# A change to a kernel

A Trainium2 kernel in Tile. Each change is traced through the code before it is run; then its result is given, and at the end why.

## The kernel

This version passes the check below.

~~~python
import math
from contextlib import ExitStack
import concourse.bass as bass
import concourse.tile as tile
from concourse import mybir
from concourse.masks import make_identity
from concourse._compat import with_exitstack
F32 = mybir.dt.float32
AF = mybir.ActivationFunctionType
ALU = mybir.AluOpType
AX = mybir.AxisListType
P = 128
EPS = 1e-5
def in_program_order(tc):
    last = {}
    for i in tc.nc.cur_bb.bb.instructions:
        if i.engine in last:
            tc.add_manual_dep(
                i,
                last[i.engine],
                mybir.DependencyInfo(mybir.DependencyClass.NoSync, mybir.DependencyReason.DATA),
                reason="program order",
            )
        last[i.engine] = i.name
@with_exitstack
def tile_xattn(
    ctx: ExitStack,
    tc: tile.TileContext,
    x: bass.AP,
    ctx_768: bass.AP,
    w_text: bass.AP,
    b_text: bass.AP,
    w_audio: bass.AP,
    b_audio: bass.AP,
    w_out: bass.AP,
    b_out: bass.AP,
    g1: bass.AP,
    beta1: bass.AP,
    g2: bass.AP,
    beta2: bass.AP,
    g_out: bass.AP,
    beta_out: bass.AP,
    out: bass.AP,
):
    nc = tc.nc
    B, L, D = x.shape
    S, DA = ctx_768.shape[1:]
    H = w_text.shape[1]
    ND, NA, NH = D // P, DA // P, H // P
    T = 4
    NG = L // (T * P)
    scale = 1.0 / math.sqrt(H)
    const = ctx.enter_context(tc.tile_pool(name="const", bufs=1))
    prep = ctx.enter_context(tc.tile_pool(name="prep", bufs=1))
    batch = ctx.enter_context(tc.tile_pool(name="batch", bufs=1))
    xio = ctx.enter_context(tc.tile_pool(name="xio", bufs=5))
    xqs = ctx.enter_context(tc.tile_pool(name="xqs", bufs=2))
    scrap = ctx.enter_context(tc.tile_pool(name="scrap", bufs=1))
    soft = ctx.enter_context(tc.tile_pool(name="soft", bufs=4))
    work = ctx.enter_context(tc.tile_pool(name="work", bufs=3))
    zs = ctx.enter_context(tc.tile_pool(name="zs", bufs=13))
    small = ctx.enter_context(tc.tile_pool(name="small", bufs=10))
    ps1 = ctx.enter_context(tc.tile_pool(name="ps1", bufs=1, space=bass.MemoryType.PSUM))
    ps2 = ctx.enter_context(tc.tile_pool(name="ps2", bufs=2, space=bass.MemoryType.PSUM))
    def bank(tag, name):
        return (ps2 if tag == "h" else ps1).tile([P, 4, P], F32, tag=tag, name=name)
    R = 32
    Q = P // R
    S1 = S + 1
    Y0 = P - S1
    YD = P
    def ypair(name):
        return ps2.tile([P, 8 * P], F32, tag="y", name=name)
    def load(name, shape, src):
        t = const.tile(shape, F32, name=name)
        nc.sync.dma_start(out=t, in_=src)
        return t
    cad = ctx_768.rearrange("b s d -> (b s) d")
    ca = {0: [load("ca0", [S, DA], cad[:S])]}
    wc = xqs.tile([P, ND, T, P], F32, tag="xq", name="wc").rearrange("p k t c -> p k (t c)")
    wcd = w_text.rearrange("(k p) h -> p k h", p=P)
    nc.sync.dma_start(out=wc[:, :2], in_=wcd[:, :2])
    nc.sync.dma_start(out=wc[:, 2:], in_=wcd[:, 2:])
    wa = load("wa", [P, NA, H], w_audio.rearrange("(k p) h -> p k h", p=P))
    ba = load("ba", [P, H], b_audio.partition_broadcast(P))
    vec_rows = const.tile([3 * NH, P], F32, name="vec_rows")
    for i, v in enumerate((g1, g2, beta2)):
        nc.sync.dma_start(
            out=vec_rows[i * NH : (i + 1) * NH, :], in_=v.rearrange("(j p) -> j p", p=P)
        )
    bc = load("bc", [P, H], b_text.partition_broadcast(P))
    groups = [(b, g) for b in range(B) for g in range(NG)]
    xs, xq = {}, {}
    def load_x(i):
        if i < len(groups):
            b, g = groups[i]
            t = xio.tile([P, T, D], F32, tag="x", name=f"x_{i}")
            nc.sync.dma_start(
                out=t,
                in_=x[b, g * T * P : (g + 1) * T * P, :].rearrange("(t p) d -> p t d", p=P),
            )
            xs[i] = t
    def spread_x(i):
        if i < len(groups):
            t = xqs.tile([P, Q, T, P], F32, tag="xq", name=f"xq_{i}")
            for a in range(Q):
                src = xs[i][a * R : (a + 1) * R].rearrange("j t (k q i) -> j q (t k) i", q=Q, i=R)
                for q in range(Q):
                    nc.sync.dma_start(
                        out=t[q * R : (q + 1) * R, a].rearrange("j t (k i) -> j (t k) i", i=R),
                        in_=src[:, q],
                    )
            xq[i] = t
    load_x(0)
    be1 = load("be1", [P, H], beta1.partition_broadcast(P))
    wo = load("wo", [P, NH, H], w_out.rearrange("(k p) h -> p k h", p=P))
    bo = load("bo", [P, H], b_out.partition_broadcast(P))
    spread_x(0)
    load_x(1)
    ca[1] = [
        load(f"ca{r}", [min(P, B * S - r), DA], cad[r : min(r + P, B * S)]) for r in range(S, B * S, P)
    ]
    go = load("go", [P, H], g_out.partition_broadcast(P))
    beo = load("beo", [P, H], beta_out.partition_broadcast(P))
    spread_x(1)
    ident = const.tile([P, P], F32, name="ident")
    make_identity(nc, ident)
    mhalf = const.tile([P, T], F32, name="mhalf")
    nc.gpsimd.memset(mhalf, -0.5)
    warm = const.tile([P, T], F32, name="warm")
    nc.scalar.activation(warm, mhalf, AF.Exp)
    pw = [ypair(f"wct_ps_{i}") for i in range(2)]
    def keep_warm(n):
        for i in range(n):
            nc.tensor.transpose(pw[1][:, (i % 4) * P : (i % 4 + 1) * P], ident, ident)
    def rsqrt(dst, v):
        nc.gpsimd.tensor_tensor(dst, v, mhalf[: v.shape[0], : v.shape[1]], ALU.pow)
    wct = const.tile([P, NH, D], F32, name="wct")
    bct = const.tile([P, NH, P], F32, name="bct")
    be1t = const.tile([P, NH, P], F32, name="be1t")
    vec = const.tile([P, 3 * NH], F32, name="vec")
    mu = [const.tile([P, ND, S1 + D], F32, name=f"mu_{i}") for i in range(2)]
    made, later = {}, {}
    def flat(t):
        return t.rearrange("p k q -> p (k q)")
    def prepare(batches, last_columns):
        b0, nb = batches[0], len(batches)
        in_slots = not last_columns
        N = nb * S
        N1 = N + last_columns
        blocks = [slice(r, min(r + P, N)) for r in range(0, N, P)]
        va, kn, mvs, krs = [], [], [], []
        def keyed_tile(name, chunks, n):
            t = prep.tile([P, chunks * (B - 1) * S], F32, name=f"{name}_{b0}", tag=name)
            return t[:, : chunks * n].rearrange("p (k n) -> p k n", n=n)
        cat = keyed_tile("cat", NA, N)
        vat = keyed_tile("vat", NH, N)
        kt = keyed_tile("kt", NH, N)
        kg = keyed_tile("kg", NH, N1)
        def turned_rows(rows, src, tag):
            n = rows.stop - rows.start
            pt = bank("prep" if in_slots or tag == "vat" else "et", f"{tag}_ps_{b0}_{rows.start}")
            for k in range(src.shape[1] // P):
                nc.tensor.transpose(
                    pt[:, k, :n], src[:n, k * P : (k + 1) * P], ident[:n, :n]
                )
            return pt[:, : src.shape[1] // P, :n]
        def product(rows, keys, weights, tag, m):
            n = rows.stop - rows.start
            pv = flat(bank("prep" if in_slots else "h", f"{tag}_ps_{b0}_{rows.start}"))
            for k in range(m):
                nc.tensor.matmul(
                    pv[:n, :],
                    lhsT=keys[:, k, rows],
                    rhs=weights[:, k, :],
                    start=(k == 0),
                    stop=(k == m - 1),
                )
            return pv[:n, :]
        for i, rows in enumerate(blocks):
            pt = turned_rows(rows, ca[b0][i], "cat")
            yield
            nc.scalar.copy(cat[:, :, rows], pt)
        yield
        def statistics(i, pv):
            n = pv.shape[0]
            va.append(prep.tile([P, H], F32, name=f"va_{b0}_{i}", tag=f"va{i}"))
            nc.vector.tensor_tensor(va[i][:n], pv, ba[:n], ALU.add)
            st = prep.tile([P, 6], F32, name=f"kst_{b0}_{i}", tag=f"kst{i}")
            nc.vector.bn_stats(st[:n], va[i][:n])
            mvs.append(prep.tile([P, 2], F32, name=f"kmv_{b0}_{i}", tag=f"kmv{i}"))
            nc.vector.bn_aggr(mvs[i][:n], st[:n])
            krs.append(prep.tile([P, 1], F32, name=f"kr_{b0}_{i}", tag=f"kr{i}"))
            nc.vector.tensor_scalar_add(krs[i][:n], mvs[i][:n, 1:2], EPS)
            rsqrt(krs[i][:n], krs[i][:n])
        def normed(i, n):
            kn.append(prep.tile([P, H], F32, name=f"kn_{b0}_{i}", tag=f"kn{i}"))
            nc.vector.tensor_scalar(
                kn[i][:n], va[i][:n], mvs[i][:n, 0:1], krs[i][:n], ALU.subtract, ALU.mult
            )
        for i, rows in enumerate(blocks):
            pv = product(rows, cat, wa, "va", NA)
            yield
            if i:
                normed(i - 1, P)
            statistics(i, pv)
        yield
        normed(len(blocks) - 1, pv.shape[0])
        for i, rows in enumerate(blocks):
            pt = turned_rows(rows, va[i], "vat")
            yield
            nc.scalar.copy(vat[:, :, rows], pt)
            pt = turned_rows(rows, kn[i], "kt")
            yield
            if last_columns:
                nc.vector.tensor_copy(kg[:, :, N:N1], bct[:, :, 0:1])
            for j in range(NH):
                nc.scalar.activation(
                    kt[:, j, rows],
                    pt[:, j, :],
                    AF.Identity,
                    scale=vec[:, NH + j : NH + j + 1],
                    bias=vec[:, 2 * NH + j : 2 * NH + j + 1],
                )
                nc.vector.tensor_scalar(
                    kg[:, j, rows], kt[:, j, rows], vec[:, j : j + 1], None, ALU.mult
                )
        yield
        per = min(ND, 4 * P // N1)
        for k0 in range(0, ND, per):
            pm = flat(bank("prep" if in_slots else "h", f"m_ps_{b0}_{k0}"))
            for k in range(k0, min(k0 + per, ND)):
                c = (k - k0) * N1
                for j in range(NH):
                    nc.tensor.matmul(
                        pm[:, c : c + N1],
                        lhsT=wct[:, j, k * P : (k + 1) * P],
                        rhs=kg[:, j, :],
                        start=(j == 0),
                        stop=(j == NH - 1),
                    )
            yield
            ks = slice(k0, min(k0 + per, ND))
            pm = pm[:, : per * N1].rearrange("p (k n) -> p k n", n=N1)
            for i, b in enumerate(batches):
                if b > 1:
                    later[b] = later.get(b) or batch.tile([P, ND, S], F32, name=f"m_{b}", tag=f"m{b}")
                m = later[b] if b > 1 else mu[b][:, :, :S]
                nc.scalar.copy(m[:, ks, :], pm[:, :, i * S : (i + 1) * S])
            if last_columns:
                nc.scalar.mul(mu[b0][:, ks, S:S1], pm[:, :, N:N1], 2.0)
        uws = [batch.tile([P, 2, S1], F32, name=f"uw_{b}", tag=f"uw{b}") for b in batches]
        vws = [batch.tile([P, H], F32, name=f"vw_{b0}_{i}", tag=f"vw{b0}_{i}") for i in range(len(blocks))]
        pu = flat(bank("prep", f"uw_ps_{b0}"))
        for i, (rows, keys, n) in enumerate(((bct, kg, N1), (be1t, kt, N))):
            for j in range(NH):
                nc.tensor.matmul(
                    pu[:, i * N1 : i * N1 + n],
                    lhsT=rows[:, j, :],
                    rhs=keys[:, j, :],
                    start=(j == 0),
                    stop=(j == NH - 1),
                )
        if nb == 1:
            by_batch = [vws[0][:S]]
        else:
            by_batch = [vws[0][:S]] + [
                batch.tile([S, H], F32, name=f"vw_{b}", tag=f"vwb{b}") for b in batches[1:]
            ]
        for b, uw, vw in zip(batches, uws, by_batch):
            made[b] = mu[b % 2], uw, vw
        yield
        for i, uw in enumerate(uws):
            for v in range(2):
                nc.vector.tensor_copy(uw[:, v, :S], pu[:, v * N1 + i * S : v * N1 + (i + 1) * S])
        if last_columns:
            nc.vector.tensor_scalar_add(uws[0][:, 0, S:], pu[:, N:N1], H * EPS)
        else:
            for uw in uws:
                nc.vector.tensor_copy(uw[:, 0, S:], made[0][1][:, 0, S:])
        for i, rows in enumerate(blocks):
            pv = product(rows, vat, wo, "vw", NH)
            yield
            nc.vector.tensor_tensor(vws[i][: pv.shape[0]], pv, bo[: pv.shape[0]], ALU.add)
        if nb > 1:
            for i, vw in list(enumerate(by_batch))[1:]:
                lo, hi = i * S, (i + 1) * S
                for r, rows in enumerate(blocks):
                    a, z = max(lo, rows.start), min(hi, rows.stop)
                    if a < z:
                        nc.sync.dma_start(
                            out=vw[a - lo : z - lo], in_=vws[r][a - rows.start : z - rows.start]
                        )
    NT = len(groups) * T
    turned = {}
    def turn(n):
        i, t = divmod(n, T)
        if n < NT:
            xt = work.tile([P, ND, P], F32, name=f"xt_{n}", tag="xt")
            nc.vector.transpose(
                xt.rearrange("p k (a j) -> p a k j", j=R),
                xq[i][:, :, t].rearrange("p a (k i) -> p a k i", i=R),
            )
            turned[n] = xt
    END = NT - 12
    CATCH_UP = (56, 58, 60, 62)
    NORMS = [1, 1, 1, 2] * 3
    batches, start = [], 0
    for size in [T] * (END // T) + [2] * 4 + [1] * 4:
        batches.append(range(start, start + size))
        start += size
    batch_of = {n: tiles for tiles in batches for n in tiles}
    def by_vector(n):
        return n % T == T - 1 or n >= NT - 2
    def applies(n):
        return 2 if n >= NT or n in CATCH_UP else 1
    def norms(n):
        if n < END:
            return bool(to_norm) and to_norm[0] % T == n % T
        return NORMS[n - END] if n - END < len(NORMS) else 2
    ys, state, kept = {}, {}, []
    class Batch:
        def __init__(self, tiles):
            f, self.tiles, self.m = tiles[0], tiles, len(tiles)
            self.uw, self.vw = made[groups[f // T][0]][1:]
            self.w = kept[0][:, groups[f // T][0], :S] if kept else self.uw[:, 1, :S]
            self.e = soft.tile([P, T, S1], F32, name=f"e_{f}", tag="e")
            def columns(name):
                return small.tile([P, T], F32, name=f"{name}_{f}", tag=name)
            self.ss, self.rs, self.mx, self.inv = map(columns, ("ss", "rs", "mx", "inv"))
            self.sz, self.sq, self.ro, self.nm = map(columns, ("sz", "sq", "ro", "nm"))
            self.z = {}
    def of(n):
        tiles = batch_of[n]
        f = tiles[0]
        if f not in state:
            state[f] = Batch(tiles)
        return state[f], slice(n - f, n - f + 1)
    def project(n, due):
        mub = made[groups[n // T][0]][0]
        xt = turned.pop(n)
        y = ypair(f"y_{n}")
        for k in reversed(range(ND)):
            w = S1 + min(k + 1, ND - 1) * P
            nc.tensor.matmul(
                y[:, Y0 : Y0 + w],
                lhsT=xt[:, k, :],
                rhs=mub[:, k, :w],
                start=(k == ND - 1),
                stop=(k == 0),
            )
            if k == ND - 1:
                nc.tensor.matmul(
                    y[:, Y0 + w : Y0 + w + P],
                    lhsT=xt[:, k, :],
                    rhs=mub[:, k, w : w + P],
                    start=True,
                    stop=True,
                )
                for s in due:
                    turn_weights(s, 0, s.m)
        ys[n] = y
    def score(n):
        i, t = divmod(n, T)
        y = ys.pop(n)
        s, c = of(n)
        e = s.e[:, n - s.tiles[0], :]
        nc.vector.tensor_tensor(e, y[:, Y0:YD], s.uw[:, 0, :], ALU.add)
        junk = scrap.tile([P, D], F32, name=f"junk_{n}", tag="junk")
        nc.vector.tensor_tensor_reduce(
            out=junk,
            in0=y[:, YD : YD + D],
            in1=xs[i][:, t, :],
            scale=1.0,
            scalar=e[:, S:S1],
            op0=ALU.mult,
            op1=ALU.add,
            accum_out=s.ss[:, c],
        )
    def row_scale(s):
        rs = s.rs[:, : s.m]
        nc.gpsimd.tensor_scalar(rs, s.ss[:, : s.m], H * EPS, None, ALU.max)
        rsqrt(rs, rs)
    def scale_scores(s):
        for q in range(s.m):
            e = s.e[:, q, :S]
            nc.vector.scalar_tensor_tensor(
                e, e, s.rs[:, q : q + 1], s.w, ALU.mult, ALU.add
            )
        nc.vector.tensor_reduce(s.mx[:, : s.m], s.e[:, : s.m, :S], AX.X, ALU.max, negate=True)
    def exponential(s):
        for q in range(s.m):
            c = slice(q, q + 1)
            e = s.e[:, q, :S]
            nc.scalar.activation(e, e, AF.Exp, bias=s.mx[:, c], accum_out=s.inv[:, c])
    def turn_weights(s, a, z):
        f = s.tiles[0]
        if a == 0:
            s.et = soft.tile([S, T, P], F32, name=f"et_{f}", tag="et")
        pe = bank("et", f"et_ps_{f}_{a}")
        for q in range(a, z):
            nc.tensor.transpose(pe[:S, q, :], s.e[:, q, :S], ident)
        nc.scalar.copy(s.et[:, a:z, :], pe[:S, a:z, :])
    def apply(n):
        s, c = of(n)
        s.h = getattr(s, "h", {})
        s.h[n] = flat(bank("h", f"h_{n}"))
        nc.tensor.matmul(
            s.h[n], lhsT=s.et[:, n - s.tiles[0], :], rhs=s.vw, start=True, stop=True
        )
    def residual(n):
        i, t = divmod(n, T)
        s, c = of(n)
        if n == s.tiles[0]:
            nc.vector.reciprocal(s.inv[:, : s.m], s.inv[:, : s.m])
        z = s.z[n] = zs.tile([P, H], F32, name=f"z_{n}", tag="z")
        nc.vector.scalar_tensor_tensor(
            z, s.h.pop(n), s.inv[:, c], xs[i][:, t, :], ALU.mult, ALU.add, accum_out=s.sz[:, c]
        )
    def squares(n):
        s, c = of(n)
        junk = scrap.tile([P, H], F32, name=f"sqj_{n}", tag="sqj")
        nc.scalar.activation(
            junk, s.z[n], AF.Square, bias=s.sz[:, c], scale=-float(H), accum_out=s.sq[:, c]
        )
    def deviations(n):
        s, c = of(n)
        m = s.m
        nc.scalar.mul(s.nm[:, :m], s.sz[:, :m], -1.0 / H)
        nc.gpsimd.tensor_scalar(
            s.ro[:, :m], s.sq[:, :m], float(H) ** -3, EPS, ALU.mult, ALU.add
        )
        rsqrt(s.ro[:, :m], s.ro[:, :m])
    def store(n):
        rows = out.rearrange("b l d -> (b l) d")
        nc.sync.dma_start(out=rows[n * P : (n + 1) * P, :], in_=of(n)[0].z[n])
    def norm_on_vector(n):
        s, c = of(n)
        z = s.z[n]
        nc.vector.scalar_tensor_tensor(z, z, s.nm[:, c], go, ALU.add, ALU.mult)
        nc.vector.scalar_tensor_tensor(z, z, s.ro[:, c], beo, ALU.mult, ALU.add)
        store(n)
    def norm_shift(s):
        f = s.tiles[0]
        s.no = small.tile([P, T], F32, name=f"no_{f}", tag="no")
        nc.vector.tensor_tensor(s.no[:, : s.m], s.nm[:, : s.m], s.ro[:, : s.m], ALU.mult)
    def norm_elsewhere(n):
        s, c = of(n)
        z = s.z[n]
        if not hasattr(s, "no"):
            norm_shift(s)
        nc.scalar.activation(z, z, AF.Identity, bias=s.no[:, c], scale=s.ro[:, c])
        yield
        nc.gpsimd.tensor_tensor(z, z, go, ALU.mult)
        nc.gpsimd.tensor_tensor(z, z, beo, ALU.add)
        store(n)
        yield
    steps = prepare([0], 1)
    keep_warm(12)
    next(steps)
    keep_warm(24)
    next(steps)
    next(steps)
    nmean = const.tile([P, ND], F32, name="nmean")
    for k in range(ND):
        nc.vector.tensor_reduce(nmean[:, k : k + 1], wc[:, k, :], AX.X, ALU.add)
        nc.vector.tensor_scalar_mul(nmean[:, k : k + 1], nmean[:, k : k + 1], -1.0 / H)
        if k % 2:
            nc.scalar.activation(
                wc[:, k, :], wc[:, k, :], AF.Identity, bias=nmean[:, k : k + 1], scale=1.0
            )
        else:
            nc.vector.tensor_scalar(wc[:, k, :], wc[:, k, :], nmean[:, k : k + 1], None, ALU.add)
    for j in range(NH):
        pt = pw[j % 2][:, (j // 2) * D : (j // 2 + 1) * D]
        for k in range(ND):
            nc.tensor.transpose(
                pt[:, k * P : (k + 1) * P], wc[:, k, j * P : (j + 1) * P], ident
            )
        if j == 1:
            next(steps)
        (nc.vector.tensor_copy if j % 2 else nc.scalar.copy)(wct[:, j, :], pt)
    pt = bank("h", "vec_ps")
    nc.tensor.transpose(pt[:, 0, : 3 * NH], vec_rows, ident[: 3 * NH, : 3 * NH])
    nc.vector.tensor_copy(vec, pt[:, 0, : 3 * NH])
    bmean = const.tile([P, 1], F32, name="bmean")
    nc.vector.tensor_reduce(bmean, bc, AX.X, ALU.add)
    nc.vector.tensor_scalar_mul(bmean, bmean, 1.0 / H)
    nc.vector.tensor_scalar(bc, bc, bmean, None, ALU.subtract)
    next(steps)
    pg = [ypair(f"g_ps_{i}") for i in range(2)]
    def gram(k):
        n = (k + 1) * P
        p = pg[k % 2][:, (k // 2) * D : (k // 2) * D + n]
        for j in range(NH):
            nc.tensor.matmul(
                p,
                lhsT=wct[:, j, k * P : (k + 1) * P],
                rhs=wct[:, j, :n],
                start=(j == 0),
                stop=(j == NH - 1),
            )
        u = mu[0][:, k, S1 : S1 + n]
        if k:
            nc.scalar.mul(u[:, : n - P], p[:, : n - P], 2.0)
        nc.vector.tensor_copy(u[:, n - P :], p[:, n - P :])
        nc.gpsimd.tensor_copy(mu[1][:, k, S1 : S1 + n], u)
    for k in range(ND - 1):
        gram(k)
    next(steps)
    for src, dst, f in ((bc, bct, 1.0), (be1, be1t, scale)):
        pt = bank("h", "rows_ps")
        for j in range(NH):
            nc.tensor.transpose(pt[:, j, :], src[:, j * P : (j + 1) * P], ident)
        nc.scalar.mul(dst, pt, f)
    next(steps)
    gram(ND - 1)
    turn(0)
    turn(1)
    next(steps)
    next(steps)
    at = {tiles[-1]: tiles for tiles in batches}
    to_apply, applied, to_norm, on_vector = [], [], [], []
    W_KEPT = 20
    def keep_w():
        kept.append(bank("prep", "w_ps"))
        for b in range(B):
            nc.scalar.copy(kept[0][:, b, :S], made[b][1][:, 1, :S])
    def ended(n, short):
        tiles = at.get(n, ())
        return [state[tiles[0]]] if tiles and (len(tiles) < T) == short else []
    n = 0
    while n < NT or applied or to_apply or to_norm or on_vector or n < NT + 3:
        i, t = divmod(n, T)
        if n < NT:
            b, g = groups[i]
            if t == 0:
                load_x(i + 2)
            if t == 2:
                spread_x(i + 2)
            if n == 2:
                steps = prepare(list(range(1, B)), 0)
                nc.gpsimd.tensor_copy(mu[1][:, :, S:S1], mu[0][:, :, S:S1])
            if t == 1 and g == 1 and b + 1 in later:
                nc.gpsimd.tensor_copy(mu[(b + 1) % 2][:, :, :S], later[b + 1])
        if n < NT:
            project(n, ended(n - 2, True))
        else:
            for s in ended(n - 2, True):
                turn_weights(s, 0, s.m)
        for s in ended(n - 2, True):
            to_apply += s.tiles
        if 0 < n <= NT:
            score(n - 1)
        ready = to_norm[: norms(n)]
        del to_norm[: len(ready)]
        elsewhere = [q for q in ready if not by_vector(q)]
        on_vector += [q for q in ready if by_vector(q)]
        elsewhere = [norm_elsewhere(q) for q in elsewhere]
        for p in elsewhere:
            next(p)
        scored = ended(n - 1, True) + ended(n - 1, False)
        for s in scored:
            row_scale(s)
        for p in elsewhere:
            next(p)
        if n == W_KEPT:
            keep_w()
        else:
            next(steps, None)
        turn(n + 2)
        for q in applied:
            residual(q)
        for s in scored:
            scale_scores(s)
        past, applied = applied, to_apply[: applies(n)]
        del to_apply[: len(applied)]
        for q in applied:
            apply(q)
        for s in ended(n - 2, False):
            turn_weights(s, 0, T // 2)
            to_apply += s.tiles[: T // 2]
        for s in ended(n - 3, False):
            turn_weights(s, T // 2, T)
            to_apply += s.tiles[T // 2 :]
        for q in past:
            squares(q)
        for s in scored:
            exponential(s)
        for q in past:
            if q == batch_of[q][-1]:
                deviations(q)
                to_norm.extend(batch_of[q])
        for q in on_vector[: 1 if n < NT else 2]:
            norm_on_vector(q)
            on_vector.remove(q)
        n += 1
    in_program_order(tc)
_INS = ["x", "ctx_768"] + [
    "L0_xattn_" + n
    for n in (
        "W_text", "b_text", "W_audio", "b_audio", "W_out", "b_out",
        "g1", "beta1", "g2", "beta2", "g_out", "beta_out",
    )
]
_OUTS = [((4, 2048, 512), "float32")]
def kernel(**inputs):
    import numpy as _np
    import concourse.bacc as _bacc
    import concourse.tile as _tile
    from concourse import mybir as _mybir
    from concourse.bass_utils import run_bass_kernel_spmd as _run
    nc = _bacc.Bacc("TRN2", target_bir_lowering=False, num_devices=1)
    arrays, args = {}, []
    for name in _INS:
        a = _np.ascontiguousarray(inputs[name])
        arrays[f"in_{name}_dram"] = a
        args.append(nc.dram_tensor(f"in_{name}_dram", a.shape, _mybir.dt.from_np(a.dtype), kind="ExternalInput").ap())
    for i, (shape, dtype) in enumerate(_OUTS):
        dt = _mybir.dt.from_np(_np.dtype(dtype))
        args.append(nc.dram_tensor(f"out_{i}_dram", shape, dt, kind="ExternalOutput").ap())
    with _tile.TileContext(nc) as tc:
        tile_xattn(tc, *args)
    r = _run(nc, [arrays], core_ids=[0])
    got = tuple(r.results[0][f"out_{i}_dram"] for i in range(len(_OUTS)))
    return got[0]
~~~

## The check

Each version is built for the chip and then run in the instruction-level simulator with its race detector on. The run must end, and the outputs must be finite and agree with the reference within bounds. A version can fail by a data race, a semaphore race, a deadlock, NaN or inf, wrong values, a read of memory that it has not written, or a refusal by the build. The simulator fills memory that was never written with NaN and refuses most reads of bytes that still belong to an earlier tile. Tile gives a tile its slot at its first write; tiles of one tag take their slots in the order in which the code first writes them, while other ready work may be reordered; a deadlock over slots is found when the kernel is built. The race detector takes semaphore waits and drains, with what follows from them, as order. Queue order serves between TensorE's matmuls and transposes, except in the row-tile case below; on another engine it does not order a compute instruction's write after an earlier compute instruction's read, whatever the distance. It also counts as data races, when nothing orders them, two engines on one PSUM bank and 32-partition quadrant, reads included; two matmuls from different row tiles of one tiling mode into one bank and quadrant; and two Pool instructions in which different Q7 cores both read or both write the same 16 partitions, the cores being counted from each operand's start partition. A wait on an engine's compute instruction covers its earlier compute instructions. Most reads of SBUF or PSUM bytes last written under another tensor's name are refused, padding included.

## Change 1, to the kernel above

~~~diff
--- before.py
+++ after.py
@@ -59,7 +59,7 @@
     soft = ctx.enter_context(tc.tile_pool(name="soft", bufs=4))
     work = ctx.enter_context(tc.tile_pool(name="work", bufs=3))
     zs = ctx.enter_context(tc.tile_pool(name="zs", bufs=13))
-    small = ctx.enter_context(tc.tile_pool(name="small", bufs=10))
+    small = ctx.enter_context(tc.tile_pool(name="small", bufs=8))
     ps1 = ctx.enter_context(tc.tile_pool(name="ps1", bufs=1, space=bass.MemoryType.PSUM))
     ps2 = ctx.enter_context(tc.tile_pool(name="ps2", bufs=2, space=bass.MemoryType.PSUM))
     def bank(tag, name):
@@ -67,10 +67,12 @@
     R = 32
     Q = P // R
     S1 = S + 1
-    Y0 = P - S1
-    YD = P
+    SH = S1 // 2
+    assert S1 == 2 * SH and Q == ND
     def ypair(name):
         return ps2.tile([P, 8 * P], F32, tag="y", name=name)
+    def parts(y):
+        return y.rearrange("p (q m) -> p q m", q=Q)
     def load(name, shape, src):
         t = const.tile(shape, F32, name=name)
         nc.sync.dma_start(out=t, in_=src)
@@ -102,20 +104,20 @@
             xs[i] = t
     def spread_x(i):
         if i < len(groups):
-            t = xqs.tile([P, Q, T, P], F32, tag="xq", name=f"xq_{i}")
-            for a in range(Q):
-                src = xs[i][a * R : (a + 1) * R].rearrange("j t (k q i) -> j q (t k) i", q=Q, i=R)
-                for q in range(Q):
-                    nc.sync.dma_start(
-                        out=t[q * R : (q + 1) * R, a].rearrange("j t (k i) -> j (t k) i", i=R),
-                        in_=src[:, q],
-                    )
+            b, g = groups[i]
+            t = xqs.tile([P, T, Q, P], F32, tag="xq", name=f"xq_{i}")
+            rows = x[b, g * T * P : (g + 1) * T * P, :].rearrange("(a j) c -> j a c", j=R)
+            for q in range(Q):
+                nc.sync.dma_start(
+                    out=t[q * R : (q + 1) * R].rearrange("j t a c -> j (t a) c"),
+                    in_=rows[:, :, q * P : (q + 1) * P],
+                )
             xq[i] = t
-    load_x(0)
+    spread_x(0)
     be1 = load("be1", [P, H], beta1.partition_broadcast(P))
     wo = load("wo", [P, NH, H], w_out.rearrange("(k p) h -> p k h", p=P))
     bo = load("bo", [P, H], b_out.partition_broadcast(P))
-    spread_x(0)
+    load_x(0)
     load_x(1)
     ca[1] = [
         load(f"ca{r}", [min(P, B * S - r), DA], cad[r : min(r + P, B * S)]) for r in range(S, B * S, P)
@@ -139,7 +141,9 @@
     bct = const.tile([P, NH, P], F32, name="bct")
     be1t = const.tile([P, NH, P], F32, name="be1t")
     vec = const.tile([P, 3 * NH], F32, name="vec")
-    mu = [const.tile([P, ND, S1 + D], F32, name=f"mu_{i}") for i in range(2)]
+    mu = [const.tile([P, ND, Q, SH + P], F32, name=f"mu_{i}") for i in range(2)]
+    def halves(t):
+        return t.rearrange("p (q m) -> p q m", q=2)
     made, later = {}, {}
     def flat(t):
         return t.rearrange("p k q -> p (k q)")
@@ -181,7 +185,8 @@
             pt = turned_rows(rows, ca[b0][i], "cat")
             yield
             nc.scalar.copy(cat[:, :, rows], pt)
-        yield
+        if not in_slots:
+            yield
         def statistics(i, pv):
             n = pv.shape[0]
             va.append(prep.tile([P, H], F32, name=f"va_{b0}_{i}", tag=f"va{i}"))
@@ -213,7 +218,7 @@
             pt = turned_rows(rows, kn[i], "kt")
             yield
             if last_columns:
-                nc.vector.tensor_copy(kg[:, :, N:N1], bct[:, :, 0:1])
+                nc.vector.tensor_scalar_mul(kg[:, :, N:N1], bct[:, :, 0:1], 2.0)
             for j in range(NH):
                 nc.scalar.activation(
                     kt[:, j, rows],
@@ -225,7 +230,8 @@
                 nc.vector.tensor_scalar(
                     kg[:, j, rows], kt[:, j, rows], vec[:, j : j + 1], None, ALU.mult
                 )
-        yield
+        if not in_slots:
+            yield
         per = min(ND, 4 * P // N1)
         for k0 in range(0, ND, per):
             pm = flat(bank("prep" if in_slots else "h", f"m_ps_{b0}_{k0}"))
@@ -242,13 +248,13 @@
             yield
             ks = slice(k0, min(k0 + per, ND))
             pm = pm[:, : per * N1].rearrange("p (k n) -> p k n", n=N1)
-            for i, b in enumerate(batches):
-                if b > 1:
-                    later[b] = later.get(b) or batch.tile([P, ND, S], F32, name=f"m_{b}", tag=f"m{b}")
-                m = later[b] if b > 1 else mu[b][:, :, :S]
-                nc.scalar.copy(m[:, ks, :], pm[:, :, i * S : (i + 1) * S])
             if last_columns:
-                nc.scalar.mul(mu[b0][:, ks, S:S1], pm[:, :, N:N1], 2.0)
+                for k in range(k0, ks.stop):
+                    nc.scalar.copy(mu[b0][:, k, :2, :SH], halves(pm[:, k - k0, :]))
+            else:
+                for i, b in enumerate(batches):
+                    later[b] = later.get(b) or batch.tile([P, ND, S1], F32, name=f"m_{b}", tag=f"m{b}")
+                    nc.scalar.copy(later[b][:, ks, :S], pm[:, :, i * S : (i + 1) * S])
         uws = [batch.tile([P, 2, S1], F32, name=f"uw_{b}", tag=f"uw{b}") for b in batches]
         vws = [batch.tile([P, H], F32, name=f"vw_{b0}_{i}", tag=f"vw{b0}_{i}") for i in range(len(blocks))]
         pu = flat(bank("prep", f"uw_ps_{b0}"))
@@ -274,7 +280,7 @@
             for v in range(2):
                 nc.vector.tensor_copy(uw[:, v, :S], pu[:, v * N1 + i * S : v * N1 + (i + 1) * S])
         if last_columns:
-            nc.vector.tensor_scalar_add(uws[0][:, 0, S:], pu[:, N:N1], H * EPS)
+            nc.vector.tensor_scalar(uws[0][:, 0, S:], pu[:, N:N1], 0.5, H * EPS, ALU.mult, ALU.add)
         else:
             for uw in uws:
                 nc.vector.tensor_copy(uw[:, 0, S:], made[0][1][:, 0, S:])
@@ -299,7 +305,7 @@
             xt = work.tile([P, ND, P], F32, name=f"xt_{n}", tag="xt")
             nc.vector.transpose(
                 xt.rearrange("p k (a j) -> p a k j", j=R),
-                xq[i][:, :, t].rearrange("p a (k i) -> p a k i", i=R),
+                xq[i][:, t].rearrange("p a (k i) -> p a k i", i=R),
             )
             turned[n] = xt
     END = NT - 12
@@ -341,22 +347,16 @@
         xt = turned.pop(n)
         y = ypair(f"y_{n}")
         for k in reversed(range(ND)):
-            w = S1 + min(k + 1, ND - 1) * P
-            nc.tensor.matmul(
-                y[:, Y0 : Y0 + w],
-                lhsT=xt[:, k, :],
-                rhs=mub[:, k, :w],
-                start=(k == ND - 1),
-                stop=(k == 0),
-            )
+            for h in range(2):
+                cols = slice(SH * h, SH + (k + 1) * R)
+                nc.tensor.matmul(
+                    parts(y)[:, 2 * h : 2 * h + 2, cols],
+                    lhsT=xt[:, k, :],
+                    rhs=mub[:, k, 2 * h : 2 * h + 2, cols],
+                    start=(k == ND - 1),
+                    stop=(k == 0),
+                )
             if k == ND - 1:
-                nc.tensor.matmul(
-                    y[:, Y0 + w : Y0 + w + P],
-                    lhsT=xt[:, k, :],
-                    rhs=mub[:, k, w : w + P],
-                    start=True,
-                    stop=True,
-                )
                 for s in due:
                     turn_weights(s, 0, s.m)
         ys[n] = y
@@ -365,12 +365,14 @@
         y = ys.pop(n)
         s, c = of(n)
         e = s.e[:, n - s.tiles[0], :]
-        nc.vector.tensor_tensor(e, y[:, Y0:YD], s.uw[:, 0, :], ALU.add)
-        junk = scrap.tile([P, D], F32, name=f"junk_{n}", tag="junk")
+        nc.vector.tensor_tensor(
+            halves(e), parts(y)[:, :2, :SH], halves(s.uw[:, 0, :]), ALU.add
+        )
+        yu = parts(y)[:, :, SH : SH + P]
         nc.vector.tensor_tensor_reduce(
-            out=junk,
-            in0=y[:, YD : YD + D],
-            in1=xs[i][:, t, :],
+            out=yu,
+            in0=yu,
+            in1=xs[i][:, t, :].rearrange("p (q m) -> p q m", q=Q),
             scale=1.0,
             scalar=e[:, S:S1],
             op0=ALU.mult,
@@ -473,9 +475,12 @@
             nc.vector.tensor_scalar(wc[:, k, :], wc[:, k, :], nmean[:, k : k + 1], None, ALU.add)
     for j in range(NH):
         pt = pw[j % 2][:, (j // 2) * D : (j // 2 + 1) * D]
-        for k in range(ND):
-            nc.tensor.transpose(
-                pt[:, k * P : (k + 1) * P], wc[:, k, j * P : (j + 1) * P], ident
+        for q in range(Q):
+            nc.tensor.matmul(
+                pt.rearrange("p (k q i) -> p q k i", q=Q, i=R)[:, q],
+                lhsT=wc[:, q, j * P : (j + 1) * P],
+                rhs=ident.rearrange("p (k i) -> p k i", i=R),
+                is_transpose=True,
             )
         if j == 1:
             next(steps)
@@ -496,15 +501,16 @@
             nc.tensor.matmul(
                 p,
                 lhsT=wct[:, j, k * P : (k + 1) * P],
-                rhs=wct[:, j, :n],
+                rhs=wct[:, j, :n].rearrange("p (k q i) -> p q k i", q=Q, i=R),
                 start=(j == 0),
                 stop=(j == NH - 1),
             )
-        u = mu[0][:, k, S1 : S1 + n]
+        p = p.rearrange("p (q m) -> p q m", q=Q)
+        u = mu[0][:, k, :, SH : SH + (k + 1) * R]
         if k:
-            nc.scalar.mul(u[:, : n - P], p[:, : n - P], 2.0)
-        nc.vector.tensor_copy(u[:, n - P :], p[:, n - P :])
-        nc.gpsimd.tensor_copy(mu[1][:, k, S1 : S1 + n], u)
+            nc.scalar.mul(u[:, :, : k * R], p[:, :, : k * R], 2.0)
+        nc.vector.tensor_copy(u[:, :, k * R :], p[:, :, k * R :])
+        nc.gpsimd.tensor_copy(mu[1][:, k, :, SH : SH + (k + 1) * R], u)
     for k in range(ND - 1):
         gram(k)
     next(steps)
@@ -521,6 +527,7 @@
     next(steps)
     at = {tiles[-1]: tiles for tiles in batches}
     to_apply, applied, to_norm, on_vector = [], [], [], []
+    M_MOVED = 3
     W_KEPT = 20
     def keep_w():
         kept.append(bank("prep", "w_ps"))
@@ -540,9 +547,11 @@
                 spread_x(i + 2)
             if n == 2:
                 steps = prepare(list(range(1, B)), 0)
-                nc.gpsimd.tensor_copy(mu[1][:, :, S:S1], mu[0][:, :, S:S1])
-            if t == 1 and g == 1 and b + 1 in later:
-                nc.gpsimd.tensor_copy(mu[(b + 1) % 2][:, :, :S], later[b + 1])
+            if t == M_MOVED and g == NG - 1 and b + 1 < B:
+                m = later[b + 1]
+                nc.gpsimd.tensor_copy(m[:, :, S:S1], mu[0][:, :, 1, SH - 1 : SH])
+                for k in range(ND):
+                    nc.gpsimd.tensor_copy(mu[(b + 1) % 2][:, k, :2, :SH], halves(m[:, k, :]))
         if n < NT:
             project(n, ended(n - 2, True))
         else:
~~~

### Trace

1. Hunks in diff order.
 - `small` goes from 10 to 8 slots per tag.
 - `Y0`/`YD` are replaced by `SH` and an assert; `parts(y)` is new.
 - `spread_x` loads from DRAM into `[P, T, Q, P]`; the order of the first loads changes.
 - `mu` becomes `[P, ND, Q, SH+P]`; `halves` is new.
 - Two yields become conditional; the last `kg` column is doubled and the constant halved.
 - `later` now also holds batch 1 and is S1 wide.
 - `turn` has a new input view.
 - `project` issues two matmuls per k; `score` writes its product into PSUM.
 - The `wc` transposes and `gram` are permuted.
 - The move into `mu` goes to `t == M_MOVED and g == NG - 1`.

2. `small`, 8 slots. D=512 and L=2048, so NG=4 and NT=64. H is 512, from the residual add with x. Batches are 13 of four tiles, 4 of two and 4 of one, 21 in all (0..20). Question: does batch i write a tag before batch i-8 has had its last read? The worst case is `nm`/`ro`, which live until the norm, and the worst pair is batch 20 (tile 63) against batch 12 (tiles 48..51).
 - Applies run 54:48, 55:49, 56:50 and 51, 57:52, 58:53 and 54, 59:55, 60:56 and 57, 61:58, 62:59 and 60, 63:61, 64:62, 65:63.
 - Residual and `deviations(63)` therefore fall in trip 66.
 - Tiles 48..51 enter `to_norm` at 57. Tiles 40..47 drain by 58 with `NORMS`, then 59 takes 48 and 49, 60 takes 50, 61 takes 51.
 Trip 61 comes before 66. Batch 19 waits on batch 11, finished by 58. `inv` and `mx` of batch 20 are written at 64, and residual(51) is at 57. `no` is never made for tiles 62 and 63. Every slot wait points backwards in program order, so there is no cycle.

3. `assert S1 == 2 * SH and Q == ND`. Q=4 and ND=4. S is not printed; `uw_ps` holds 2·3·S columns in 512, so S ≤ 85. The assert needs S odd, which the printed lines cannot settle. S=77 gives S1=78, SH=39, and is used below.

4. `spread_x`. `rows` is `[32, 16, 512]`, with the 16 being (t, a). The destination `t[q*R:(q+1)*R]` merges to `[32, 16, 128]` and the source slice is `[32, 16, 128]`. Partition q·32+j holds row t·128+a·32+j, columns q·128..q·128+127. Partitions are stepped by dim 0 only and the last dim is contiguous. After `turn`, `xt[q·32+i, k, a·32+j]` is x[row a·32+j, feature q·128+k·32+i]. Chunk k now means features q·128+k·32+i, so the weights must follow the same permutation.

5. Weights. `wc[:, q, ...]` holds feature q·128+p. The transpose output view `"p (k q i) -> p q k i"[:, q]` puts p=k·32+i at k·128+q·32+i, so chunk k of `wct` has column order (q, i), matching the partition order in step 4. Is the operand order right? The old `transpose(pt[:, k, :n], src[:n, ...], ident[:n, :n])` gives 128 output partitions and n columns, which is data as `lhsT` and identity as `rhs`. The Trainium skill's TensorE page gives out = in.T @ identity. The output is fp32, so the paired half-word writes of narrow transposes do not arise, and it stays in one bank. `start` is left at its default; nothing accumulates there.

6. `gram`. The `rhs` view orders columns (q, k', i) for k' ≤ k, a total of n ≤ 512. `out` is flat `[P, n]` while `rhs` has three free dims of the same product. A builder insisting on equal ranks would refuse it; the printed lines do not show such a check. Reading back as `(q m)` with m=(k+1)·32, the first k·32 are doubled and the last 32 are single: the lower block triangle with a plain diagonal. `mu[0]` and `mu[1]` receive columns 39..39+(k+1)·32 for all four q.

7. `project`. `parts(y)` is `[P, 4, 256]`. h=0 touches q 0,1 in bank 0, h=1 touches q 2,3 in bank 1. At k=3, h=0 has columns 0..166 twice, 334 in all; h=1 has 39..166, 256 in all. Both fit a bank. The start at k=3 covers the widest range, so each later column accumulates onto written bits, and each bank has a single group. Are any unwritten `mu` bytes read? For k=0, h=0 reads 0..70 of q 0,1: 0..38 from the score copy, 39..70 from gram. h=1 starts at 39. None. The interleaved `turn_weights` uses the `et` bank.

8. `score`. `parts(y)[:, :2, :39]` against `halves(e)` is `[P,2,39]`, and column 77 is the bias column. `yu` is columns 39..166 of all q, all written, and pairs with x feature q·128+m, which matches k'·32+i. The output into PSUM is fp32 with one PSUM tensor input, legal by the skill's PSUM page. In and out are the same pattern. The next `y` in that slot waits for the release after this instruction.

9. Constants. The `kg` column is 2b, so the `pm` column is 2Wb, and the `mu` column copied from it is 2Wb, as before. `pu[:, N:N1]` is 2b·b, times 0.5 plus H·EPS is the old value. `bct` is written before that step, since the `[0]` generator keeps every yield.

10. Prepare for 1..3. Yields: 2 cat, 2 va, 1, 4 vat/kt, 2 m, 1, 2 vw, 14 in all. The first `next` is at n=2. The m copies fall at n=12 and n=13, and `made` is set at n=13. The last `prep` bank is read at n=16, and `keep_w` takes that tag at n=20. Where a yield vanished, the copy out of the `prep` bank is still emitted before the next matmul into it.

11. The move. At n=15 `later[1]` is complete and `mu[1]` is first projected at n=16. At n=31 `mu[0]` is rewritten while project(31) uses `mu[1]`. At n=47 `mu[1]` is rewritten while `mu[0]` is in use. Does the n=31 copy overwrite the bias column that the preceding GpSimd copy still reads? The write takes its value from `m[:, :, S:S1]`, which that copy produced, so the read-after-write wait on it also orders the overwrite. The same value goes back, leaving it available at n=47. Each core stays on its own partitions.

12. Start order. `wc` takes one `xq` slot and `xq_0` the other; `xq_1` waits for `wc`, and its DMAs come last in the prologue, after `wo`, `be1` and `ca[1]`. `xq_{i+2}` is written at trip 4i+2 and the last `turn` of `xq_i` is at 4i+1. No cycle.

13. Space. `mu` grows 2496 B, `later` about 1280 B; `junk` frees 2048 B and `small` at least 288 B. Net growth is about 1.4 KiB. DA is not printed, so no total can be formed.

14. Weighing. No certain fault was found. Residual risks are a builder check on the flat gram output, the parity of S, and the small growth in space. The riskiest new access is the GpSimd rewrite of `mu[0]` at n=31, closed by the dependence through `m[:, :, S:S1]` and by the last PE read of `mu[0]` at n=15. The forecast is a pass.

Verdict before the run: it passes the check (chance of passing: 84 in 100).

### Result

The version passed the check.

## Why change 1 passed

A near version read memory that it had not written, or went out of bounds:

~~~text
RuntimeError: Attempt to read data for sbuf tensor m_1_822 (id: 137) accessed memory that's partially uninitialized
~~~

From that version to this one:

~~~diff
--- before.py
+++ after.py
@@ -186,5 +186,6 @@
             yield
             nc.scalar.copy(cat[:, :, rows], pt)
-        yield
+        if not in_slots:
+            yield
         def statistics(i, pv):
             n = pv.shape[0]
@@ -230,5 +231,6 @@
                     kg[:, j, rows], kt[:, j, rows], vec[:, j : j + 1], None, ALU.mult
                 )
-        yield
+        if not in_slots:
+            yield
         per = min(ND, 4 * P // N1)
         for k0 in range(0, ND, per):
~~~

The tightest place is the timing of `later[1]`, the tile `m_1`. The generator `prepare(list(range(1, B)), 0)` fills it, while `t == M_MOVED and g == NG - 1` copies it at trip 15, near the top of the trip and before that trip's `next(steps, None)`.

With two row blocks and two chunks of m (which S=77 gives; S is not printed), the generator has 14 yields and gets its first `next` at trip 2. The two copies `nc.scalar.copy(later[b][:, ks, :S], ...)` are therefore emitted in trips 12 and 13, ahead of the move. What keeps this right is `if not in_slots:` before two `yield` lines, since `in_slots` is true for this call.

The near version has both yields unconditional, so the copies fall in trips 14 and 15. The second one is emitted by the `next` of trip 15, after the move. `halves(m[:, k, :])` for k=2 and 3 then reads columns that nothing has written yet. The message says just that: `m_1_822` is "partially uninitialized".

The deciding rule is the simulator's refusal of unwritten bytes, stated by the check and the message. The ordering comes from the code: a reader emitted before its writer gets no dependence on it.

On a chip. No chip run of this version is shown, and a pass in the simulator leaves that open.

The trace in hindsight. Steps 10 and 11 decided it: 14 yields, copies at n=12 and n=13, and "At n=15 `later[1]` is complete". The recount agrees. Step 14 ranked the rewrite of `mu[0]` at n=31 as riskiest, while the near run shows that the narrow margin lay in `m_1` at n=15. The result settles step 3's parity doubt, since the assert held so S is odd, step 6's doubt about the flat gram output, and step 13's doubt about space. S=77 was an assumption. The near message fits its two blocks and two chunks but does not prove the number.

To carry over. When a change makes a consumer in an unrolled loop read a tile filled by a stepped generator, count the yields up to the last write and compare that trip with the consumer's, including which comes first within a shared trip.
